# A change to a kernel

A Trainium2 kernel in raw Bass. Each change is traced through the code before it is run; then its result is given, and at the end why.

## The inputs

From the reference program:

~~~python
kernel_name = 'mk_perceiver_d1_seqx_r2_7e8c6c'
~~~

The reference program's inputs, by name, type and shape:

~~~text
x: float32 [4, 128, 1024]
ctx_2048: float32 [4, 2048, 1024]
L0_xattn_Wq: float32 [1024, 1024]
L0_xattn_bq: float32 [1024]
L0_xattn_Wkv: float32 [1024, 2048]
L0_xattn_bkv: float32 [2048]
L0_xattn_Wp: float32 [1024, 1024]
L0_xattn_bp: float32 [1024]
L0_attn_Wq: float32 [1024, 1024]
L0_attn_bq: float32 [1024]
L0_attn_Wk: float32 [1024, 1024]
L0_attn_bk: float32 [1024]
L0_attn_Wv: float32 [1024, 1024]
L0_attn_bv: float32 [1024]
L0_attn_Wo: float32 [1024, 1024]
L0_attn_bo: float32 [1024]
L0_ffn_gate_up_packed: int32 [5632, 128]
L0_ffn_gate_up_scales: float16 [8, 5632]
L0_ffn_down_packed: int32 [1024, 352]
L0_ffn_down_scales: float16 [22, 1024]
~~~

## The kernel

This version passes the check below. Parts that the changes do not touch are left out, as marked.

~~~python
from contextlib import ExitStack
import numpy as np
import concourse.bass as bass
from concourse import mybir
ALU = mybir.AluOpType
ACT = mybir.ActivationFunctionType
AX = mybir.AxisListType
F32 = mybir.dt.float32
F16 = mybir.dt.float16
U16 = mybir.dt.uint16
I32 = mybir.dt.int32
P = 128
B, S, D = 4, 128, 1024
T = B * S // P
HEADS, HD = 16, 64
KD = D // P
HALF = 512
NKV = 4 * 2048
KVT = NKV // P
X_SCALE, W_SCALE, K_SCALE = 16.0, 256.0, 64.0
UNSCALE = 1.0 / (X_SCALE * W_SCALE)
MAGIC = 1.5 * 2.0 ** 23
LEVELS = 127.0
# ... lines 24 to 26 left out
NB = 3
GROUP_ROWS = 16
GROUPS = P // GROUP_ROWS
NCH_UP, NCH = NB * WORD // 2, NB * WORD // 2 + 2 * NB
# ... lines 31 to 33 left out
PROB_UNIT = 2.0 ** 24
# ... lines 35 to 42 left out
        self.turn_sems, self.turns = [self.sem(f"turn_{n}") for n in ("turned", "hi", "lo")], 0
        self.row_added, self.rows_added = self.sem("row_added"), 0
        self.norm_sems, self.norms = [self.sem(f"norm_{n}") for n in ("steps", "var", "root", "rows")], 0
    def sem(self, name):
        return self.all.enter_context(self.nc.semaphore(name))
    def sb(self, ctx, name, shape, dt):
        return ctx.enter_context(self.nc.sbuf_tensor(name, shape, dt))
# ... lines 50 to 92 left out
class Turner:
    STEPS = 3 * T + 5
    def __init__(self, chip, ctx, banks, src, block_of, xt_hi, xt_lo, ident32, normed=None, stats=None,
# ... lines 96 to 98 left out
        self.turned, self.hi_ready, self.lo_ready = chip.turn_sems
        self.step, self.var_ready, self.root_ready, self.rows_ready = chip.norm_sems
        self.units = [(t, h) for t in range(T) for h in range(2)]
        self.first, self.norms = chip.turns * len(self.units), chip.norms
# ... lines 103 to 110 left out
    def tensor(self, pe):
        for n, (t, h) in enumerate(self.units):
            if self.normed is not None and h == 0:
                pe.wait_ge(self.rows_ready, self.norms * T + t + 1)
            if n >= len(self.banks):
                pe.wait_ge(self.lo_ready, self.first + n - len(self.banks) + 1)
# ... lines 117 to 119 left out
            last.then_inc(self.turned, 1)
    def wait_tile(self, pe, t):
        pe.wait_ge(self.lo_ready, self.first + 2 * t + 2)
# ... lines 123 to 126 left out
    def scalar(self, act):
# ... lines 128 to 130 left out
        for n, (t, h) in enumerate(self.units):
            act.wait_ge(self.turned, self.first + n + 1)
            self.nc.scalar.activation(self.xt_hi[self.part(t, h)], self.blocks(n), ACT.Copy,
                                      scale=X_SCALE).then_inc(self.hi_ready, 1)
    def vector(self, dve):
        nc = self.nc
        if self.normed is not None:
# ... lines 138 to 148 left out
            nc.vector.tensor_scalar(var, self.aggr[:, :, 1], LN_EPS, None, ALU.add).then_inc(self.var_ready, 1)
            dve.wait_ge(self.var_ready, self.norms + 1)
            rsqrt_steps(nc, dve, self.step, at + 3 * T, self.root_ready, self.norms + 1, var, root, tmp, rstd)
            for t in range(T):
                nc.vector.tensor_scalar(self.src[:, t, :], self.normed[:, t, :], self.aggr[:, t, 0:1],
                                        rstd[:, t:t + 1], ALU.subtract, ALU.mult).then_inc(self.rows_ready, 1)
        for n, (t, h) in enumerate(self.units):
            dve.wait_ge(self.hi_ready, self.first + n + 1)
# ... lines 157 to 160 left out
class WeightPanels:
    def __init__(self, chip, ctx, tag, sources, to=None):
# ... lines 163 to 165 left out
        self.summed, self.taken = chip.sem(f"{tag}_summed"), chip.sem(f"{tag}_taken")
# ... lines 167 to 180 left out
    def high(self, act, n):
        act.wait_ge(self.loaded[n % 2], 16 * (n // 2 + 1))
        if n >= 2 and self.in_ring[n]:
            act.wait_ge(self.summed, T * (n - 1))
# ... lines 185 to 191 left out
def project(chip, tag, panels, first, count, split_first, split_after, rows, addend, out, added=None, beside=None,
# ... lines 193 to 195 left out
    with ExitStack() as ctx:
# ... lines 197 to 210 left out
        def _(dve):
# ... lines 212 to 217 left out
            for n in range(count):
                for t in range(T):
                    dve.wait_ge(panels.summed, T * (first + n) + t + 1)
                    nc.vector.scalar_tensor_tensor(out=out(n, t), in0=acc[T * (n % 2) + t][:], scalar=UNSCALE,
                                                   in1=addend(n, t), op0=ALU.mult,
                                                   op1=ALU.add).then_inc(panels.taken, 1)
                    if stats is not None and n == count - 1 and t > 0:
                        dve.wait_ge(panels.taken, T * (first + n) + t)
# ... lines 226 to 228 left out
            dve.wait_ge(panels.taken, T * (first + count))
# ... lines 230 to 232 left out
        def _(pe):
            turner.tensor(pe)
            for n in range(count):
                w_hi, w_lo = panels.parts[first + n]
                pe.wait_ge(panels.lo_ready, first + n + 1)
                for t in range(T):
                    if n == 0:
                        turner.wait_tile(pe, t)
                    if n >= 2:
                        pe.wait_ge(panels.taken, T * (first + n - 2) + t + 1)
# ... lines 243 to 247 left out
                    last.then_inc(panels.summed, 1)
        @block.gpsimd
        def _(pool):
            if added is not None:
                rows_, row = added
                pool.wait_ge(chip.rows_loaded, 16 * chip.loads)
                nc.gpsimd.tensor_tensor(rows_[:], rows_[:], row.unsqueeze(1).to_broadcast((P, T, D)),
                                        ALU.add).then_inc(chip.row_added, 1)
# ... lines 256 to 262 left out
class Queries:
    def __init__(self, chip, ctx, q, exp_scale, twice):
        self.nc, self.q, self.exp_scale, self.twice = chip.nc, q, exp_scale, twice
        self.amax, self.scale, self.inv = (chip.sb(ctx, f"qq_{n}", [P, T, HEADS], F32) for n in ("amax", "scale", "inv"))
        self.magic = chip.sb(ctx, "qq_magic", [P, 1], F32)
        self.scaled, self.step = chip.sem("qq_scaled"), chip.sem("qq_steps")
    def vector(self, dve):
        nc = self.nc
        nc.vector.tensor_scalar(self.q[:], self.q[:], HD ** -0.5, None, ALU.mult).then_inc(self.scaled, 1)
# ... lines 272 to 278 left out
        nc.vector.reciprocal(self.inv[:], self.scale[:]).then_inc(self.scaled, 1)
        nc.vector.tensor_scalar(self.exp_scale[:].rearrange("p h t -> p t h"), self.scale[:], 1.0 / K_SCALE, None,
                                ALU.mult).then_inc(self.scaled, 1)
    def gpsimd(self, pool):
# ... lines 283 to 286 left out
        for t in range(T):
            nc.gpsimd.tensor_tensor(heads_of(q[:, t, :]), heads_of(q[:, t, :]), per_head(self.inv[:, t, :]),
                                    ALU.mult).then_inc(step, 1)
        pool.wait_ge(step, 1 + T)
        for t in range(T):
            nc.gpsimd.tensor_tensor(heads_of(q[:, t, :]), heads_of(q[:, t, :]), rounder, ALU.add).then_inc(step, 1)
# ... lines 293 to 298 left out
def keys_and_values(chip, ctx_d, rows, rows_loaded, w_hi, w_lo, bias, kt_d, v_d, vmax, ident16, queries, q_t, heads):
# ... lines 300 to 302 left out
    with ExitStack() as ctx:
# ... lines 304 to 306 left out
        amax, scale, inv, scale64 = (chip.sb(ctx, f"kv_{n}", [P, HEADS], F32) for n in ("amax", "scale", "inv", "sc64"))
# ... lines 308 to 315 left out
        summed, taken = chip.sem("kv_summed"), chip.sem("kv_taken")
# ... lines 317 to 331 left out
        def _(sp):
            def load(row, s):
                sp.dma_start(rows[s][:], row).then_inc(rows_loaded[s], 16)
            def turn_keys(u, s):
                sp.wait_ge(parts_ready, u + 1)
                sp.sem_inc(keys_begun, 1)
                sp.dma_start_transpose(kt[:, :, s * P:(s + 1) * P], parts[s][:].rearrange("p h c d -> p (h c d)"))\
                    .then_inc(keys_turned[s], 16)
            def store_keys(i):
                for s in range(2):
                    sp.wait_ge(keys_turned[s], 16 * (i + 1))
                    sp.sem_inc(keys_begun, 1)
                dst = kt_d[:, :, bass.ds(i * (2 * P), 2 * P)].rearrange("h p n -> p h n")
                sp.dma_start(dst, kt[:]).then_inc(k_stored, 16)
            def body(i, first, last):
# ... lines 347 to 350 left out
                if not first:
                    sp.wait_ge(k_stored, 16 * i)
                    sp.sem_inc(keys_begun, 1)
# ... lines 354 to 376 left out
        def _(pe):
# ... lines 378 to 387 left out
            def products(u, s, c):
# ... lines 389 to 392 left out
                last.then_inc(summed, 1)
# ... lines 394 to 406 left out
        def _(act):
            def rows_high(n, s, parted):
                act.wait_ge(rows_loaded[s], 16 * n + 16)
                if parted is not None:
                    act.wait_ge(summed, parted)
                nc.scalar.activation(xt_hi[s][:], rows[s][:], ACT.Copy, scale=X_SCALE).then_inc(hi_ready, 1)
# ... lines 413 to 417 left out
            def body(i, first, last):
                for s in range(2):
                    u = 2 * i + s
                    if not (last and s == 1):
                        rows_high(i + s, 1 - s, None if first and s == 0 else NC * u)
# ... lines 423 to 426 left out
                    if not first:
# ... lines 428 to 430 left out
                    if not (first and s == 0):
# ... lines 432 to 436 left out
        def _(dve):
            def rows_low(u, s):
                dve.wait_ge(hi_ready, u + 1)
                nc.vector.scalar_tensor_tensor(out=xt_lo[s][:], in0=rows[s][:], scalar=X_SCALE, in1=xt_hi[s][:],
                                               op0=ALU.mult, op1=ALU.subtract).then_inc(lo_ready, 1)
            def key_chunk(u, s, c):
                dve.wait_ge(summed, NC * u + c + 1)
                cols = slice(c * HALF, (c + 1) * HALF)
                nc.vector.scalar_tensor_tensor(out=key[s][:, cols], in0=acc[c][:], scalar=UNSCALE,
                                               in1=bias[:, cols], op0=ALU.mult, op1=ALU.add).then_inc(taken, 1)
            def quantise(u, s):
                n = STEPS * u
                dve.wait_ge(taken, NC * u + 2)
                nc.vector.tensor_reduce(amax[:], heads_of(key[s][:]), AX.X, ALU.max,
                                        apply_absolute_value=True).then_inc(step, 1)
                dve.wait_ge(step, n + 1)
                nc.vector.tensor_scalar(scale[:], amax[:], 1.0 / LEVELS, 1e-8, ALU.mult, ALU.max).then_inc(step, 1)
                dve.wait_ge(step, n + 2)
                nc.vector.reciprocal(inv[:], scale[:]).then_inc(step, 1)
                nc.vector.tensor_scalar(scale64[:], scale[:], K_SCALE, None, ALU.mult).then_inc(step, 1)
                dve.wait_ge(step, n + 4)
                nc.vector.tensor_tensor(heads_of(key[s][:]), heads_of(key[s][:]), per_head(inv[:]),
                                        ALU.mult).then_inc(step, 1)
                dve.wait_ge(step, n + 5)
                nc.vector.tensor_scalar(key[s][:], key[s][:], MAGIC, MAGIC, ALU.add, ALU.subtract).then_inc(step, 1)
                dve.wait_ge(step, n + 6)
                nc.vector.tensor_tensor(heads_of(key[s][:]), heads_of(key[s][:]), per_head(scale64[:]),
                                        ALU.mult).then_inc(int_ready, 1)
# ... lines 465 to 468 left out
            def value_chunk(u, s, c):
                dve.wait_ge(summed, NC * u + c + 1)
                cols = slice(c * HALF, (c + 1) * HALF)
                h = (c - 2) * (HALF // HD)
                nc.vector.scalar_tensor_tensor(
                    out=val[:, h:h + HALF // HD, s, :], in0=acc[c][:].rearrange("p (h d) -> p h d", d=HD),
                    scalar=UNSCALE, in1=bias[:, cols].rearrange("p (h d) -> p h d", d=HD),
                    op0=ALU.mult, op1=ALU.add).then_inc(taken, 1)
# ... lines 477 to 481 left out
            def body(i, first, last):
                for s in range(2):
# ... lines 484 to 489 left out
                    if s == 0 and not first:
# ... lines 491 to 494 left out
                    value_max(u, s, first and s == 0)
# ... lines 496 to 505 left out
class HeadLoads:
# ... lines 507 to 509 left out
        self.kt_loaded, self.v_loaded = [chip.sem(f"at_kt_loaded{j}") for j in range(2)], chip.sem("at_v_loaded")
    def place(self, chip, ctx):
        self.kt.append(chip.sb(ctx, "at_kt1", [P, NKV], F16)[:])
    def room_for_values(self, chip, ctx):
        self.v_raw = chip.sb(ctx, "at_v_raw", [P, KVT, HD], F32)[:]
    def rest(self, sp, tiles):
        at = slice(NKV * 3 // 4, tiles * P)
        sp.dma_start(self.kt[0][:, at], self.kt_d[0, :, at]).then_inc(self.kt_loaded[0], 16)
    def own_keys(self, sp, u, rows):
        sp.dma_start_transpose(self.kt[0][:, u * P:(u + 1) * P].unsqueeze(1), rows).then_inc(self.kt_loaded[0], 16)
    def keys(self, sp, head, j, quarters):
        n = NKV // 4
        for q in quarters:
            sp.dma_start(self.kt[j][:, q * n:(q + 1) * n],
                         self.kt_d[bass.ds(head, 1), :, q * n:(q + 1) * n].rearrange("a p n -> (a p) n"))\
                .then_inc(self.kt_loaded[j], 16)
    def values(self, sp, head):
        sp.dma_start(self.v_raw, self.v_d[bass.ds(head, 1)].rearrange("a p n d -> (a p) n d"))\
            .then_inc(self.v_loaded, 16)
def attend_quantised(chip, q_t, exp_scale, heads, v_scale, col, twice, o, ident32, ident16, x_d, x, stores):
    nc = chip.nc
    SLOTS = 2 * T
    SC = 1024
    CH = NKV // SC
    GB = SC // P
    EC = NKV // 2
    PAIRS = HEADS // 2
# ... lines 537 to 543 stand in the diff
    vs_spread, scales_ready = chip.sem("vs_spread"), chip.sem("vs_ready")
    q_ready, v_quantised = chip.sem("at_q_ready"), chip.sem("at_v_quant")
# ... lines 546 to 556 stand in the diff
        v_int = [v_room[:, j] for j in range(2)]
        q_pair = [chip.sb(ctx, f"at_q{j}", [P, T * P], F16) for j in range(2)]
        qs_pair = [chip.sb(ctx, f"at_qs{j}", [P, T], F32) for j in range(2)]
        vs_pair = [chip.sb(ctx, f"at_vs{j}", [P, HD], F32) for j in range(2)]
        vi_head = chip.sb(ctx, "at_vi", [P, HD], F32)
        o_pair = [chip.sb(ctx, f"at_o{j}", [P, T, HD], F32) for j in range(2)]
# ... lines 563 to 583 stand in the diff
            body(0, True, False)
            with eng.Fori(1, PAIRS - 1) as i:
                body(i, False, False)
            body(PAIRS - 1, False, True)
        @block.sync
        def _(sp):
            def turn_probabilities(g, n):
                sp.wait_ge(exp_done, EXP0 + 2 * g + 1)
                sp.sem_inc(dma_begun, 1)
# ... lines 593 to 598 stand in the diff
                    if n % T == T - 1 and not last:
                        j = n // T
                        sp.wait_ge(filled, CH * (i * SLOTS + T * (j + 1)))
                        sp.sem_inc(dma_begun, 1)
                        heads.keys(sp, 2 * i + j + 2, j, QUARTERS[0])
                    if n == 0 and not first:
                        heads.keys(sp, 2 * i + 1, 1, QUARTERS[1])
                    if n == T and not last:
                        heads.keys(sp, 2 * i + 2, 0, QUARTERS[1])
                    if n == (2 if first else 1):
                        sp.wait_ge(v_quantised, 2 * i + 1)
                        heads.values(sp, 2 * i + 1)
# ... lines 611 to 616 stand in the diff
            heads.keys(sp, 1, 1, (1, 3, 2, 0))
            each_pair(sp, body)
            sp.wait_ge(filled, CH * T * (HEADS - 1))
# ... lines 620 to 625 stand in the diff
            pool.sem_inc(o_moved, MOVED0)
            rounder = magic[:].unsqueeze(2).to_broadcast((P, KVT, HD))
            nc.gpsimd.memset(magic[:], MAGIC).then_inc(magic_set, 1)
            pool.wait_ge(magic_set, 1)
            def fetch(head, j):
                nc.gpsimd.tensor_copy(q_pair[j][:], q_t[:, bass.ds(head, 1), :].rearrange("p a n -> p (a n)"))\
                    .then_inc(q_ready, 1)
                nc.gpsimd.tensor_copy(qs_pair[j][:], exp_scale[:, bass.ds(head, 1), :].rearrange("p a n -> p (a n)"))\
                    .then_inc(q_ready, 1)
                pool.wait_ge(scales_ready, 2)
                nc.gpsimd.tensor_copy(vs_pair[j][:], v_scale[:, 0, bass.ds(head * HD, HD)]).then_inc(v_step, 1)
                nc.gpsimd.tensor_copy(vi_head[:], v_scale[:, 1, bass.ds(head * HD, HD)]).then_inc(v_step, 1)
                pool.wait_ge(v_step, 4 * head + 2)
                pool.wait_ge(v_loaded, 16 * head + 16)
                nc.gpsimd.tensor_tensor(v_raw, v_raw, vi_head[:].unsqueeze(1).to_broadcast((P, KVT, HD)),
                                        ALU.mult).then_inc(v_step, 1)
                pool.wait_ge(v_step, 4 * head + 3)
                nc.gpsimd.tensor_tensor(v_raw, v_raw, rounder, ALU.add).then_inc(v_step, 1)
                pool.wait_ge(v_step, 4 * head + 4)
# ... lines 645 to 652 stand in the diff
                for j in range(2):
                    move_out(i, j)
                    if not last:
                        fetch(2 * i + 2 + j, j)
            each_pair(pool, body)
            pool.wait_ge(o_moved, MOVED0 + HEADS)
        @block.tensor
# ... lines 660 to 668 stand in the diff
                pe.wait_ge(copied, COPIED0 + h * CH + pos - 1)
                for b in range(SC // HALF):
                    cols = slice(c * SC + b * HALF, c * SC + (b + 1) * HALF)
                    last = nc.tensor.matmul(score[pos % 2][:, b * HALF:(b + 1) * HALF], q_pair[j][:, t * P:(t + 1) * P],
                                            kt[j][:, cols], start=True, stop=True)
                last.then_inc(filled, 1)
            def turns(g, n, k):
                if k == 0:
# ... lines 677 to 684 stand in the diff
                    last = nc.tensor.transpose(turn[BANK[k]][:, b, :], prob[n % 2][1][:, at:at + P].bitcast(F16),
# ... lines 686 to 707 stand in the diff
            def inputs_ready(i, n):
                if n % T == 0:
                    k, j = n // SLOTS, (n % SLOTS) // T
                    pe.wait_ge(kt_loaded[j], (i + k) * 64 + (96, 64)[j])
                    pe.wait_ge(q_ready, 4 * (i + k) + 2 * j + 2)
            def finish_slot(i, n, c):
                ii, m = (i, n - 1) if n else (i - 1, SLOTS - 1)
                g = i * SLOTS + n - 1
# ... lines 716 to 733 stand in the diff
                for n in range(SLOTS):
                    for c in range(CH):
                        ahead, pos = (n + 1, c + AHEAD) if c + AHEAD < CH else (n + 2, c + AHEAD - CH)
                        if not (last and ahead >= SLOTS):
                            if pos == 0:
                                inputs_ready(i, ahead)
                            scores(i * SLOTS + ahead, ahead, pos)
                        if not (first and n == 0):
                            finish_slot(i, n, c)
            for k in range(KD):
                last = nc.tensor.transpose(spread[1][:, k * P:(k + 1) * P], vmax[:, k * P:(k + 1) * P], ident32[:])
            last.then_inc(vs_turned, 1)
            inputs_ready(0, 0)
            for c in range(CH + AHEAD):
                scores(c // CH, c // CH, c % CH)
                if c == 1:
                    pe.wait_ge(vs_reduced, 1)
                    for q in range(2):
                        for k in range(KD):
                            last = nc.tensor.transpose(spread[q][:, k * P:(k + 1) * P],
                                                       col[:, q, k:k + 1].to_broadcast((P, P)), ident32[:])
                        last.then_inc(vs_spread, 1)
            pe.wait_ge(scales_ready, 2)
            for i in range(PAIRS):
                body(i, i == 0, i == PAIRS - 1)
            for c in range(CH):
                finish_slot(PAIRS, 0, c)
        @block.vector
        def _(dve):
            dve.sem_inc(copied, COPIED0)
            dve.sem_inc(inv_step, INV0)
            dve.sem_inc(o_taken, TAKEN0)
            def copy(i, n, pos):
                h, c = i * SLOTS + n, ORDER[pos]
                if c in (2, 3):
# ... lines 769 to 776 stand in the diff
                nc.vector.tensor_scalar(sc[n % 2][:, c * SC:(c + 1) * SC], score[pos % 2][:], 1.0, None, ALU.mult, ALU.max,
                                        accum_out=part_max[n % 2][:, c:c + 1]).then_inc(copied, 1)
            def find_max(h, n):
                dve.wait_ge(copied, COPIED0 + (h + 1) * CH)
                nc.vector.tensor_reduce(neg_max[n % 2][:], part_max[n % 2][:], AX.X, ALU.max, negate=True)\
                    .then_inc(bias_step, 1)
            def make_bias(h, n):
                dve.wait_ge(bias_step, h + 1)
# ... lines 785 to 840 stand in the diff
                    dve.wait_ge(q_ready, 2)
                    find_max(0, 0)
                    make_bias(0, 0)
# ... lines 844 to 856 stand in the diff
            act.sem_inc(out_s, OUT0)
            for q in range(2):
                act.wait_ge(vs_spread, q + 1)
# ... lines 860 to 887 stand in the diff
def rotate(nc, pool, y, step, n, cos, sin, swapped):
    for t in range(T):
        rows = heads_of(y[:, t, :])
        pairs, out = (a.rearrange("p r (i e) -> p r i e", e=2) for a in (rows, swapped[:, t]))
        table = sin.rearrange("p (i e) -> p i e", e=2)
        for e in range(2):
            nc.gpsimd.tensor_tensor(out[:, :, :, e], pairs[:, :, :, 1 - e],
                                    table[:, :, e].unsqueeze(1).to_broadcast((P, HEADS, HD // 2)),
                                    ALU.mult).then_inc(step, 1)
    pool.wait_ge(step, n + 2 * T)
    for t in range(T):
        rows = heads_of(y[:, t, :])
        nc.gpsimd.tensor_tensor(rows, rows, cos.unsqueeze(1).to_broadcast((P, HEADS, HD)),
                                ALU.mult).then_inc(step, 1)
    pool.wait_ge(step, n + 3 * T)
    for t in range(T):
        rows = heads_of(y[:, t, :])
        nc.gpsimd.tensor_tensor(rows, rows, swapped[:, t], ALU.add).then_inc(step, 1)
    pool.wait_ge(step, n + 4 * T)
    return n + 4 * T
def attend_causal(chip, y_q, y_k, y_v, mask, o, ident32):
    nc = chip.nc
    turned, q_out, k_out = chip.sem("ca_turned"), chip.sem("ca_q_out"), chip.sem("ca_k_out")
    scored, masked, maxed = chip.sem("ca_scored"), chip.sem("ca_masked"), chip.sem("ca_maxed")
    exps_done, p_turned, p_out = chip.sem("ca_exp"), chip.sem("ca_p_turned"), chip.sem("ca_p_out")
    summed, inv_ready, o_ready = chip.sem("ca_summed"), chip.sem("ca_inv"), chip.sem("ca_o")
    HG = 4
    groups = [(t, c) for t in range(T) for c in range(HEADS // HG)]
# ... lines 916 to 918 left out
    with ExitStack() as ctx:
# ... lines 920 to 924 left out
        total = [chip.sb(ctx, f"ca_tot{j}", [P, HG], F32) for j in range(2)]
        inv = [chip.sb(ctx, f"ca_inv{j}", [P, HG], F32) for j in range(2)]
        with ExitStack() as tctx:
# ... lines 928 to 932 left out
            def _(pe):
                for n, (t, h) in enumerate(units):
# ... lines 935 to 941 left out
                    last.then_inc(turned, 1)
            @block.scalar
            def _(act):
                for n, (t, h) in enumerate(units):
                    act.wait_ge(turned, n + 1)
# ... lines 947 to 949 left out
            def _(dve):
                for n, (t, h) in enumerate(units):
                    dve.wait_ge(turned, n + 1)
# ... lines 953 to 956 left out
        turn = [chip.ps(ctx, f"ca_turn{n}", [P, HG, P], F32) for n in range(2)]
        outp = [chip.ps(ctx, f"ca_outp{n}", [P, HG, P], F32) for n in range(2)]
        block = ctx.enter_context(nc.Block())
        @block.tensor
        def _(pe):
            def scores(g):
# ... lines 963 to 965 left out
                for j in range(HG):
                    h = head_of(c, j)
                    rows, tok = slice(HD * (h % 2), HD * (h % 2) + HD), slice(t * P, (t + 1) * P)
# ... lines 969 to 971 left out
            def turns(g):
                pe.wait_ge(exps_done, HG * (g + 1))
                if g >= 2:
                    pe.wait_ge(p_out, g - 1)
                for j in range(HG):
                    last = nc.tensor.transpose(turn[g % 2][:, j, :], s[g % 2][:, j, :], ident32[:])
                last.then_inc(p_turned, 1)
            def sums(g):
                t, c = groups[g]
                pe.wait_ge(p_out, g + 1)
                if g >= 2:
                    pe.wait_ge(o_ready, g - 1)
                for j in range(HG):
                    h = head_of(c, j)
                    last = nc.tensor.matmul(outp[g % 2][:, j, 0:HD], p_t[g % 2][:, j, :], y_v[:, t, h * HD:(h + 1) * HD],
                                            start=True, stop=True)
                last.then_inc(summed, 1)
            scores(0)
            for g in range(G):
                if g + 1 < G:
                    scores(g + 1)
                turns(g)
                if g >= 1:
                    sums(g - 1)
            sums(G - 1)
        @block.vector
        def _(dve):
            def masks(g):
# ... lines 1000 to 1002 left out
                nc.vector.scalar_tensor_tensor(out=s[g % 2][:], in0=score[g % 2][:], scalar=HD ** -0.5,
                                               in1=mask[:].unsqueeze(1).to_broadcast((P, HG, P)), op0=ALU.mult,
                                               op1=ALU.add).then_inc(masked, 1)
                dve.wait_ge(masked, g + 1)
                nc.vector.tensor_reduce(neg_max[g % 2][:], s[g % 2][:], AX.X, ALU.max, negate=True).then_inc(maxed, 1)
            def outputs(g):
                t, c = groups[g]
                dve.wait_ge(summed, g + 1)
                nc.vector.reciprocal(inv[g % 2][:], total[g % 2][:]).then_inc(inv_ready, 1)
                dve.wait_ge(inv_ready, g + 1)
                nc.vector.tensor_tensor(
                    o[:, t, :].rearrange("p (c h e d) -> p c h e d", h=HG, e=2, d=HD)[:, c // 2, :, c % 2, :],
                    outp[g % 2][:, :, 0:HD], inv[g % 2][:].unsqueeze(2).to_broadcast((P, HG, HD)),
                    ALU.mult).then_inc(o_ready, 1)
# ... lines 1017 to 1025 left out
        def _(act):
            def exps(g):
                act.wait_ge(maxed, g + 1)
                if g >= 2:
                    act.wait_ge(inv_ready, g - 1)
                for j in range(HG):
                    nc.scalar.activation(s[g % 2][:, j, :], s[g % 2][:, j, :], ACT.Exp, bias=neg_max[g % 2][:, j:j + 1],
                                         accum_out=total[g % 2][:, j:j + 1]).then_inc(exps_done, 1)
            def turned_out(g):
                act.wait_ge(p_turned, g + 1)
                if g >= 2:
                    act.wait_ge(summed, g - 1)
                nc.scalar.activation(p_t[g % 2][:], turn[g % 2][:], ACT.Copy).then_inc(p_out, 1)
# ... lines 1039 to 1047 left out
class Weights:
    STEPS = 11
    def __init__(self, chip, ctx, tag, words, scale):
        self.nc, self.words, self.scale = chip.nc, words, scale
# ... lines 1052 to 1058 left out
    def make(self, dve, c, words, freed, count):
        nc, at = self.nc, self.STEPS * c
        scale = self.scale[:, c, :]
# ... lines 1062 to 1074 left out
        nc.vector.tensor_tensor(self.fine[:], scale, self.coarse[:], ALU.subtract).then_inc(self.step, 1)
# ... lines 1076 to 1079 left out
        for part, dst in ((self.coarse, self.hi), (self.fine, self.lo)):
            nc.vector.tensor_tensor(dst[c % 2][:], codes, part[:].unsqueeze(1).to_broadcast((P, WORD, HALF)),
                                    ALU.mult).then_inc(self.ready, 1)
    def wait(self, pe, c):
        pe.wait_ge(self.ready, 2 * (c + 1))
def feed_forward(chip, turning, xt_hi, xt_lo, words_d, scales_d, x, y, out_d):
# ... lines 1086 to 1094 left out
    with ExitStack() as ctx:
# ... lines 1096 to 1098 left out
        scale = chip.sb(ctx, "ff_scale", [P, NCH, HALF], F16)
# ... lines 1100 to 1110 left out
        summed, sig_ready, hid_step = chip.sem("ff_summed"), chip.sem("ff_sig"), chip.sem("ff_hid_steps")
# ... lines 1112 to 1121 left out
        def _(sp):
# ... lines 1123 to 1127 left out
            for k in range(GROUPS):
                sp.dma_start(scale[k * GROUP_ROWS:(k + 1) * GROUP_ROWS, :, :].rearrange("p c n -> p (c n)"),
                             scales_d[k].rearrange("c n -> (c n)").rearrange("(a n) -> a n", a=1)
                             .to_broadcast((GROUP_ROWS, NCH * HALF))).then_inc(raw_loaded, 16)
# ... lines 1132 to 1141 left out
        def _(pe):
            turner.tensor(pe)
            turner.wait_tile(pe, T - 1)
            for c in range(NCH_UP):
                weights.wait(pe, c)
                w_hi, w_lo = weights.hi[c % 2], weights.lo[c % 2]
                for j in range(QC):
# ... lines 1149 to 1156 left out
                    last.then_inc(summed, 1)
            for m, (half, b) in enumerate(down):
# ... lines 1159 to 1162 left out
                for t in range(T):
# ... lines 1164 to 1169 left out
                    last.then_inc(summed, 1)
        @block.vector
        def _(dve):
# ... lines 1173 to 1183 left out
            def hidden(c, j):
                dve.wait_ge(sig_ready, QC * c + j + 1)
                nc.vector.scalar_tensor_tensor(out=sig[j][:], in0=acc[j][0][:], scalar=UP_OUT, in1=sig[j][:],
                                               op0=ALU.mult, op1=ALU.mult).then_inc(hid_step, 1)
# ... lines 1188 to 1190 left out
                nc.vector.scalar_tensor_tensor(out=hid[j][:], in0=acc[j][1][:], scalar=UP_OUT * H_SCALE,
                                               in1=sig[j][:], op0=ALU.mult, op1=ALU.mult).then_inc(hid_ready, 1)
            def take(half, t):
                dve.wait_ge(summed, UP_SUMMED + T * (NB * half + NB - 1) + t + 1)
                nc.vector.tensor_scalar(y[:, t, half * HALF:(half + 1) * HALF], halves[half][t][:], DOWN_OUT, None,
                                        ALU.mult).then_inc(taken, 1)
            def finish(t):
                dve.wait_ge(squared, t + 1)
                total, var, root, tmp, rstd = (small[:, k, t:t + 1] for k in range(5))
                nc.vector.tensor_scalar(var, total, 1.0 / D, RMS_EPS, ALU.mult, ALU.add).then_inc(mean_ready, 1)
                dve.wait_ge(mean_ready, t + 1)
                rsqrt_steps(nc, dve, norm_step, 5 * t, root_ready, t + 1, var, root, tmp, rstd)
                nc.vector.scalar_tensor_tensor(out=y[:, t, :], in0=y[:, t, :], scalar=rstd, in1=x[:, t, :],
                                               op0=ALU.mult, op1=ALU.add).then_inc(out_ready, 1)
# ... lines 1205 to 1222 left out
        def _(act):
            def hidden(c, j):
                act.wait_ge(summed, QC * c + j + 1)
                if c:
                    act.wait_ge(hid_ready, QC * (c - 1) + j + 1)
                nc.scalar.activation(sig[j][:], acc[j][0][:], ACT.Sigmoid, scale=UP_OUT).then_inc(sig_ready, 1)
# ... lines 1229 to 1231 left out
            nc.scalar.activation(scale[:, 0, :], scale[:, 0, :], ACT.Copy, scale=SC_SCALE).then_inc(scaled, 1)
            turner.scalar(act)
            nc.scalar.activation(scale[:, 1:NCH, :], scale[:, 1:NCH, :], ACT.Copy, scale=SC_SCALE).then_inc(scaled, 1)
# ... lines 1235 to 1237 left out
            for t in range(T):
# ... lines 1239 to 1241 left out
                nc.scalar.activation(sq, y[:, t, :], ACT.Square, accum_out=small[:, 0, t:t + 1]).then_inc(squared, 1)
# ... lines 1243 to 1255 left out
def build(nc, a, out_d):
    chip = Chip(nc)
# ... lines 1258 to 1264 left out
    with chip.all, ExitStack() as whole:
# ... lines 1266 to 1271 left out
        with ExitStack() as cross:
# ... lines 1273 to 1277 left out
            col = chip.sb(cross, "vs_col", [P, 2, KD], F32)
# ... lines 1279 to 1343 left out
def kernel(x, ctx_2048, L0_xattn_Wq, L0_xattn_bq, L0_xattn_Wkv, L0_xattn_bkv, L0_xattn_Wp, L0_xattn_bp,
# ... lines 1345 to 1349 left out
    exps = -np.arange(0, HD, 2, dtype=np.float32) / np.float32(HD)
# ... lines 1351 to 1365 left out
    ds = np.zeros((NB * GROUPS, D), np.float16)
    ds[:INNER // P] = np.asarray(L0_ffn_down_scales)
    ds = ds.reshape(NB, GROUPS, 2, HALF).transpose(1, 2, 0, 3).reshape(GROUPS, 2 * NB, HALF)
# ... lines 1369 to 1392 left out
~~~

## The check

Each version is built for the chip and then run in the instruction-level simulator with its race detector on. The run must end, and the outputs must be finite and agree with the reference within bounds. A version can fail by a data race, a semaphore race, a deadlock, NaN or inf, wrong values, a read of memory that it has not written, or a refusal by the build. The simulator fills memory that was never written with NaN and refuses most reads of bytes that still belong to an earlier tile.

## Change 1, to the kernel above

~~~diff
--- before.py
+++ after.py
@@ -537,7 +537,8 @@
     AHEAD = 2
     LN_TOP = float(np.log(255.0))
     ORDER = (2, 3, 6, 7, 4, 0, 1, 5)
-    BANK = (0, 1, 1, 0)
+    BANK = (0, 1, 0)
+    TAIL = 3 * SC
     QUARTERS = ((1, 3), (2, 0))
     vmax = v_scale[:, 1, :]
     vs_turned, vs_step, vs_reduced = chip.sem("vs_turned"), chip.sem("vs_steps"), chip.sem("vs_reduced")
@@ -546,11 +547,12 @@
     v_step, filled, copied = chip.sem("at_v_steps"), chip.sem("at_filled"), chip.sem("at_copied")
     bias_ready, bias_step, exp_done = chip.sem("at_bias_ready"), chip.sem("at_bias_steps"), chip.sem("at_exp")
     dma_turned = [chip.sem(f"at_dma_turned{j}") for j in range(2)]
-    turned, out_v, out_s = chip.sem("at_turned"), chip.sem("at_out_vector"), chip.sem("at_out_scalar")
+    tail_turned = [chip.sem(f"at_tail_turned{j}") for j in range(2)]
+    turned, out_s, tail_summed = chip.sem("at_turned"), chip.sem("at_out_scalar"), chip.sem("at_tail_summed")
     summed, dma_summed = chip.sem("at_summed"), chip.sem("at_dma_summed")
     dma_begun, magic_set = chip.sem("at_dma_begun"), chip.sem("at_magic_set")
     inv_step, o_taken, o_moved = chip.sem("at_inv_steps"), chip.sem("at_o_taken"), chip.sem("at_o_moved")
-    COPIED0, EXP0, TURNED0, DMA0, OUT0, SUMMED0, DSUM0, INV0, TAKEN0, MOVED0 = 2, 4, 8, 16, 1, 4, 2, 4, 2, 2
+    COPIED0, EXP0, TURNED0, DMA0, OUT0, SUMMED0, DSUM0, INV0, TAKEN0, MOVED0 = 2, 4, 6, 16, 1, 3, 2, 4, 2, 2
     with ExitStack() as ctx:
         magic = chip.sb(ctx, "at_magic", [P, 1], F32)
         v_room = twice[:].rearrange("p t h c d -> p (t h c d)").rearrange("p (j k d) -> p j k d", j=2, d=HD)
@@ -563,21 +565,22 @@
         part_max = [chip.sb(ctx, f"at_pmax{j}", [P, CH], F32) for j in range(2)]
         neg_max = [chip.sb(ctx, f"at_nmax{j}", [P, 1], F32) for j in range(2)]
         bias = [chip.sb(ctx, f"at_bias{j}", [P, 1], F32) for j in range(2)]
-        part_sum = [chip.sb(ctx, f"at_psum{j}", [P, 2], F32) for j in range(2)]
-        total = [chip.sb(ctx, f"at_total{j}", [P, 1], F32) for j in range(2)]
-        inv = [chip.sb(ctx, f"at_inv{j}", [P, 1], F32) for j in range(2)]
+        part_sum = [chip.sb(ctx, f"at_psum{j}", [P, T, 2], F32) for j in range(2)]
+        total = [chip.sb(ctx, f"at_total{j}", [P, T], F32) for j in range(2)]
+        inv = [chip.sb(ctx, f"at_inv{j}", [P, T], F32) for j in range(2)]
         heads.place(chip, ctx)
         sc = [chip.sb(ctx, f"at_sc{j}", [P, NKV], F32) for j in range(2)]
         prob = [[sc[j][:].bitcast(U16)[:, at:at + EC] for at in (0, NKV)] for j in range(2)]
         heads.room_for_values(chip, ctx)
-        probt = [chip.sb(ctx, f"at_probt{k}", [P, GB, P], F16) for k in range(4)]
+        probt = [chip.sb(ctx, f"at_probt{k}", [P, GB, P], F16) for k in range(3)]
+        probt_tail = [chip.sb(ctx, f"at_probt_tail{j}", [P, GB, P], F16) for j in range(2)]
         probt_dma = [chip.sb(ctx, f"at_probt_dma{j}", [P, EC // P, P], F16) for j in range(2)]
         kt, v_raw, kt_loaded, v_loaded = heads.kt, heads.v_raw, heads.kt_loaded, heads.v_loaded
         score = [chip.ps(ctx, f"at_score{j}", [P, SC], F32) for j in range(2)]
         turn_banks = chip.ps(ctx, "at_turn", [P, 2, GB, P], F16)
         outp_banks = chip.ps(ctx, "at_outp", [P, 2, HALF], F32)
         turn = [turn_banks[:, j] for j in range(2)]
-        outp = [outp_banks[:, j] for j in range(2)]
+        outp = [outp_banks[:, j, 0:T * HD].rearrange("p (t d) -> p t d", d=HD) for j in range(2)]
         spread = [turn_banks[:].rearrange("p j b n -> p (j b n)").bitcast(F32), outp_banks[:].rearrange("p j n -> p (j n)")]
         block = ctx.enter_context(nc.Block())
         def each_pair(eng, body):
@@ -593,6 +596,12 @@
                 sp.wait_ge(dma_summed, DSUM0 + g + 1 - 2)
                 sp.sem_inc(dma_begun, 1)
                 sp.dma_start_transpose(probt_dma[n % 2][:], prob[n % 2][0].bitcast(F16)).then_inc(dma_turned[n % 2], 16)
+            def turn_tail(g, n):
+                sp.wait_ge(exp_done, EXP0 + 2 * g + 2)
+                sp.sem_inc(dma_begun, 1)
+                sp.wait_ge(tail_summed, DSUM0 + g + 1 - 2)
+                sp.sem_inc(dma_begun, 1)
+                sp.dma_start_transpose(probt_tail[n % 2][:], prob[n % 2][1][:, TAIL:].bitcast(F16)).then_inc(tail_turned[n % 2], 16)
             def body(i, first, last):
                 for n in range(SLOTS):
                     turn_probabilities(i * SLOTS + n, n)
@@ -611,6 +620,7 @@
                     if n == T + 1 and not last:
                         sp.wait_ge(v_quantised, 2 * i + 2)
                         heads.values(sp, 2 * i + 2)
+                    turn_tail(i * SLOTS + n, n)
             sp.wait_ge(*stores[1])
             heads.values(sp, 0)
             sp.wait_ge(*stores[0])
@@ -620,6 +630,7 @@
             sp.dma_start(x[:], x_d).then_inc(chip.rows_loaded, 16)
             for j in range(2):
                 sp.wait_ge(dma_turned[j], DMA0 + 16 * (HEADS * T // 2))
+                sp.wait_ge(tail_turned[j], DMA0 + 16 * (HEADS * T // 2))
             sp.wait_ge(v_loaded, 16 * HEADS)
         @block.gpsimd
         def _(pool):
@@ -645,8 +656,9 @@
                 nc.gpsimd.tensor_tensor(v_int[j], v_raw, rounder, ALU.subtract).then_inc(v_quantised, 1)
             def move_out(i, j):
                 head = 2 * i + j
-                pool.wait_ge(o_taken, TAKEN0 + i * SLOTS + T * (j + 1))
-                nc.gpsimd.tensor_copy(o[:, :, bass.ds(head * HD, HD)], o_pair[j][:]).then_inc(o_moved, 1)
+                pool.wait_ge(o_taken, TAKEN0 + head + 1)
+                nc.gpsimd.tensor_tensor(o[:, :, bass.ds(head * HD, HD)], o_pair[j][:],
+                                        vs_pair[j][:].unsqueeze(1).to_broadcast((P, T, HD)), ALU.mult).then_inc(o_moved, 1)
             fetch(0, 0)
             fetch(1, 1)
             def body(i, first, last):
@@ -660,9 +672,11 @@
         def _(pe):
             for j in range(2):
                 pe.sem_inc(dma_turned[j], DMA0)
+                pe.sem_inc(tail_turned[j], DMA0)
             pe.sem_inc(turned, TURNED0)
             pe.sem_inc(summed, SUMMED0)
             pe.sem_inc(dma_summed, DSUM0)
+            pe.sem_inc(tail_summed, DSUM0)
             def scores(h, n, pos):
                 n, c = n % SLOTS, ORDER[pos]
                 j, t = n // T, n % T
@@ -677,8 +691,6 @@
                     pe.wait_ge(exp_done, EXP0 + 2 * g + 2)
                     pe.wait_ge(out_s, OUT0 + 3 * g)
                 elif k == 2:
-                    pe.wait_ge(out_v, g + 1)
-                elif k == 3:
                     pe.wait_ge(out_s, OUT0 + 3 * g + 1)
                 for b in range(GB):
                     at = k * SC + b * P
@@ -686,22 +698,26 @@
                                                ident16[:])
                 last.then_inc(turned, 1)
             def sums(g, n, k):
-                if k == 1:
-                    pe.wait_ge(out_v, g + 1)
-                else:
-                    pe.wait_ge(out_s, OUT0 + 3 * g + (1, None, 2, 3)[k])
+                pe.wait_ge(out_s, OUT0 + 3 * g + k + 1)
                 for b in range(GB):
-                    last = nc.tensor.matmul(outp[n % 2][:, 0:HD], probt[k][:, b, :], v_int[n // T][:, EC // P + k * GB + b, :],
-                                            start=False, stop=False)
+                    last = nc.tensor.matmul(outp[n // T][:, n % T, :], probt[k][:, b, :],
+                                            v_int[n // T][:, EC // P + k * GB + b, :], start=False, stop=False)
                 last.then_inc(summed, 1)
+            def tail_sums(i, g, n):
+                pe.wait_ge(tail_turned[n % 2], DMA0 + 16 * (i * (SLOTS // 2) + n // 2 + 1))
+                for b in range(GB):
+                    last = nc.tensor.matmul(outp[n // T][:, n % T, :], probt_tail[n % 2][:, b, :],
+                                            v_int[n // T][:, 7 * GB + b, :], start=False, stop=False)
+                last.then_inc(tail_summed, 1)
             def dma_sums(i, g, n, half):
                 if half == 0:
                     if n % T == 0:
-                        pe.wait_ge(v_quantised, 2 * i + n // T + 1)
-                    pe.wait_ge(o_taken, TAKEN0 + g + 1 - 2)
+                        head = 2 * i + n // T
+                        pe.wait_ge(v_quantised, head + 1)
+                        pe.wait_ge(o_taken, TAKEN0 + head + 1 - 2)
                     pe.wait_ge(dma_turned[n % 2], DMA0 + 16 * (i * (SLOTS // 2) + n // 2 + 1))
                 for b in range(half * 2 * GB, (half + 1) * 2 * GB):
-                    last = nc.tensor.matmul(outp[n % 2][:, 0:HD], probt_dma[n % 2][:, b, :], v_int[n // T][:, b, :],
+                    last = nc.tensor.matmul(outp[n // T][:, n % T, :], probt_dma[n % 2][:, b, :], v_int[n // T][:, b, :],
                                             start=(b == 0), stop=(b == 4 * GB - 1))
                 if half == 1:
                     last.then_inc(dma_summed, 1)
@@ -716,18 +732,16 @@
                 if c == 0:
                     turns(g, m, 0)
                     turns(g, m, 1)
-                elif c == 2:
-                    turns(g, m, 2)
                 elif c == 3:
                     dma_sums(ii, g, m, 0)
                 elif c == 4:
-                    turns(g, m, 3)
+                    turns(g, m, 2)
                 elif c == 5:
                     sums(g, m, 0)
                     sums(g, m, 1)
                 elif c == 6:
                     sums(g, m, 2)
-                    sums(g, m, 3)
+                    tail_sums(ii, g, m)
                 elif c == 7:
                     dma_sums(ii, g, m, 1)
             def body(i, first, last):
@@ -769,8 +783,11 @@
                     dve.wait_ge(exp_done, EXP0 + 2 * (h - 2) + 1)
                 elif c in (6, 7):
                     dve.wait_ge(exp_done, EXP0 + 2 * (h - 2) + 2)
-                elif c in (4, 5):
-                    dve.wait_ge(turned, TURNED0 + 4 * (h - 2) + 2 * (c - 4) + 2)
+                elif c == 4:
+                    dve.wait_ge(turned, TURNED0 + 3 * (h - 2) + 2)
+                elif c == 5:
+                    dve.wait_ge(turned, TURNED0 + 3 * (h - 2) + 3)
+                    dve.wait_ge(tail_turned[n % 2], DMA0 + 16 * (i * (SLOTS // 2) + n // 2))
                 else:
                     dve.wait_ge(dma_turned[n % 2], DMA0 + 16 * (i * (SLOTS // 2) + n // 2))
                 dve.wait_ge(filled, h * CH + pos + 1)
@@ -785,56 +802,36 @@
                 j, t = (n % SLOTS) // T, n % T
                 nc.vector.tensor_scalar(bias[n % 2][:], neg_max[n % 2][:], qs_pair[j][:, t:t + 1], LN_TOP,
                                         ALU.mult, ALU.add).then_inc(bias_ready, 1)
-            def turned_out(g):
-                dve.wait_ge(turned, TURNED0 + 4 * g + 2)
-                dve.wait_ge(summed, SUMMED0 + 4 * (g - 1) + 2)
-                nc.vector.tensor_copy(probt[1][:].bitcast(U16), turn[BANK[1]][:].bitcast(U16)).then_inc(out_v, 1)
-            def total_sum(g, n):
-                dve.wait_ge(exp_done, EXP0 + 2 * g + 2)
-                nc.vector.tensor_reduce(total[n % 2][:], part_sum[n % 2][:], AX.X, ALU.add).then_inc(inv_step, 1)
-            def inverse(g, n):
-                dve.wait_ge(inv_step, INV0 + 2 * g + 1)
-                nc.vector.reciprocal(inv[n % 2][:], total[n % 2][:]).then_inc(inv_step, 1)
-            def output(i, g, n):
-                dve.wait_ge(inv_step, INV0 + 2 * g + 2)
-                dve.wait_ge(dma_summed, DSUM0 + g + 1)
-                j, t = n // T, n % T
-                if t == 0:
-                    dve.wait_ge(o_moved, 2 * i + j + 1 - 2 + MOVED0)
-                nc.vector.scalar_tensor_tensor(out=o_pair[j][:, t, :], in0=outp[n % 2][:, 0:HD], scalar=inv[n % 2][:],
-                                               in1=vs_pair[j][:], op0=ALU.mult, op1=ALU.mult).then_inc(o_taken, 1)
+            def total_sum(head, j):
+                dve.wait_ge(exp_done, EXP0 + 2 * T * (head + 1))
+                nc.vector.tensor_reduce(total[j][:], part_sum[j][:], AX.X, ALU.add).then_inc(inv_step, 1)
+            def inverse(head, j):
+                dve.wait_ge(inv_step, INV0 + 2 * head + 1)
+                nc.vector.reciprocal(inv[j][:], total[j][:]).then_inc(inv_step, 1)
+            def output(head, j):
+                dve.wait_ge(inv_step, INV0 + 2 * head + 2)
+                dve.wait_ge(dma_summed, DSUM0 + T * (head + 1))
+                dve.wait_ge(o_moved, MOVED0 + head + 1 - 2)
+                nc.vector.tensor_tensor(o_pair[j][:], outp[j], inv[j][:].unsqueeze(2).to_broadcast((P, T, HD)),
+                                        ALU.mult).then_inc(o_taken, 1)
             def body(i, first, last):
                 for n in range(SLOTS):
                     g = i * SLOTS + n
-                    before = not (first and n == 0)
                     for c in range(CH):
                         ahead, pos = (n + 1, c + AHEAD) if c + AHEAD < CH else (n + 2, c + AHEAD - CH)
                         if not (last and ahead >= SLOTS):
                             copy(i, ahead, pos)
-                        if c == 0 and not (first and n < 2):
-                            output(i if n >= 2 else i - 1, g - 2, (n - 2) % SLOTS)
-                        if c == 1 and before:
-                            turned_out(g - 1)
-                        if c == 5:
-                            biased = not (last and ahead >= SLOTS)
-                            if biased:
-                                find_max(i * SLOTS + ahead, ahead)
-                            if before:
-                                total_sum(g - 1, (n - 1) % SLOTS)
-                            if biased:
-                                make_bias(i * SLOTS + ahead, ahead)
-                        if c == 6 and before:
-                            inverse(g - 1, (n - 1) % SLOTS)
-            dve.wait_ge(vs_turned, 1)
-            nc.vector.tensor_reduce(col[:, 0, :], spread[1].rearrange("p (k n) -> p k n", n=P), AX.X, ALU.max)\
-                .then_inc(vs_step, 1)
-            dve.wait_ge(vs_step, 1)
-            nc.vector.tensor_scalar(col[:, 0, :], col[:, 0, :], 1.0 / LEVELS, 1e-8, ALU.mult, ALU.max)\
-                .then_inc(vs_step, 1)
-            dve.wait_ge(vs_step, 2)
-            nc.vector.reciprocal(col[:, 1, :], col[:, 0, :]).then_inc(vs_step, 1)
-            dve.wait_ge(vs_step, 3)
-            nc.vector.tensor_scalar(col[:, 0, :], col[:, 0, :], PROB_UNIT, None, ALU.mult).then_inc(vs_reduced, 1)
+                        done = None if n % T > 1 or first and n < 2 else 2 * i - 1 + n // T
+                        j = (n // T + 1) % 2
+                        if done is not None and n % T == 0 and c == 5:
+                            total_sum(done, j)
+                        if done is not None and n % T == 0 and c == 6:
+                            inverse(done, j)
+                        if done is not None and n % T == 1 and c == 0:
+                            output(done, j)
+                        if c == 5 and not (last and ahead >= SLOTS):
+                            find_max(i * SLOTS + ahead, ahead)
+                            make_bias(i * SLOTS + ahead, ahead)
             for c in range(CH + AHEAD):
                 copy(0, c // CH, c % CH)
                 if c == CH - 1:
@@ -844,13 +841,10 @@
             for stored, count in stores:
                 dve.wait_ge(stored, count)
             each_pair(dve, body)
-            g = HEADS * T - 1
-            output(PAIRS - 1, g - 1, SLOTS - 2)
-            turned_out(g)
-            total_sum(g, SLOTS - 1)
-            inverse(g, SLOTS - 1)
-            output(PAIRS - 1, g, SLOTS - 1)
-            dve.wait_ge(o_taken, TAKEN0 + HEADS * T)
+            total_sum(HEADS - 1, 1)
+            inverse(HEADS - 1, 1)
+            output(HEADS - 1, 1)
+            dve.wait_ge(o_taken, TAKEN0 + HEADS)
         @block.scalar
         def _(act):
             act.sem_inc(exp_done, EXP0)
@@ -860,28 +854,29 @@
                 nc.scalar.activation(v_scale[:, q, :], spread[q], ACT.Copy).then_inc(scales_ready, 1)
             for stored, count in stores:
                 act.wait_ge(stored, count)
-            def exps(g, n, e):
+            def exps(i, g, n, e):
+                j, t = n // T, n % T
                 if e == 0:
                     act.wait_ge(bias_ready, g + 1)
-                    act.wait_ge(inv_step, INV0 + 2 * (g - 2) + 1)
-                j, t = n // T, n % T
+                    if t == 0:
+                        act.wait_ge(inv_step, INV0 + 2 * (2 * i + j - 2) + 1)
                 nc.scalar.activation(prob[n % 2][e], sc[n % 2][:, e * EC:(e + 1) * EC], ACT.Exp, bias=bias[n % 2][:],
-                                     scale=qs_pair[j][:, t:t + 1], accum_out=part_sum[n % 2][:, e:e + 1])\
+                                     scale=qs_pair[j][:, t:t + 1], accum_out=part_sum[j][:, t, e:e + 1])\
                     .then_inc(exp_done, 1)
             def turned_out(g, k):
-                act.wait_ge(turned, TURNED0 + 4 * g + k + 1)
-                act.wait_ge(summed, SUMMED0 + 4 * (g - 1) + k + 1)
+                act.wait_ge(turned, TURNED0 + 3 * g + k + 1)
+                act.wait_ge(summed, SUMMED0 + 3 * (g - 1) + k + 1)
                 nc.scalar.activation(probt[k][:].bitcast(U16), turn[BANK[k]][:].bitcast(U16), ACT.Copy).then_inc(out_s, 1)
             def body(i, first, last):
                 for n in range(SLOTS):
                     g = i * SLOTS + n
-                    exps(g, n, 0)
+                    exps(i, g, n, 0)
                     if not (first and n == 0):
-                        for k in (0, 2, 3):
+                        for k in range(3):
                             turned_out(g - 1, k)
-                    exps(g, n, 1)
+                    exps(i, g, n, 1)
             each_pair(act, body)
-            for k in (0, 2, 3):
+            for k in range(3):
                 turned_out(HEADS * T - 1, k)
             act.wait_ge(out_s, OUT0 + 3 * HEADS * T)
     chip.loads += 1
~~~

### Trace

1. Hunks in order.
 - 537: `BANK` has three entries; `TAIL = 3 * SC`.
 - 546: adds `tail_turned[2]` and `tail_summed`, drops `out_v`; `TURNED0` 8→6, `SUMMED0` 4→3.
 - 563: `part_sum` is [P,T,2], `total` and `inv` are [P,T]; three `probt` plus two `probt_tail`; `outp[j]` is viewed as [P,T,HD] of bank j.
 - 593, 611, 620: SP adds `turn_tail`, its call at the end of each slot, and a final wait.
 - 645: Pool's `move_out` multiplies by `vs_pair` and waits once per head.
 - 660–716: PE presets, three turns, `tail_sums`, sums into `outp[n // T][:, n % T, :]`.
 - 769: waits of `copy` for chunks 4 and 5.
 - 785: per-head `total_sum`, `inverse`, `output`; it also deletes eleven lines from `dve.wait_ge(vs_turned, 1)` to the increment of `vs_reduced`.
 - 844: the DVE epilogue.
 - 860: ACT's `exps` takes i, and all three turns leave through ACT.

2. New presets. `TURNED0 = 6` is two slots of three turns. In the prelude, `copy` with h=0 and c=4 waits for 6 + 3·(−2) + 2 = 2, and c=5 waits for 3; the PE preset of 6 meets both. `SUMMED0 = 3`: ACT at g=0 waits for 3 − 3 + k + 1 = k + 1, at most 3. `tail_turned[j]` starts at 16 and c=5 in pair 0 with n=0 waits for 16. These counts agree.

3. The SP tail transpose. `turn_tail` waits for `exp_done` 4 + 2g + 2, so the second half of prob has been written, and for `tail_summed` 2 + g − 1. At g=0 that is 1 against a preset of 2. At g=2 it is 3, which is the completion of `tail_sums` for g=0, the earlier reader of that buffer. Source columns 3072..4095 of `prob[..][1]` give 8 blocks of 128, and `probt_tail` is [P, 8, P]. Both transposes are issued by SP, so they are one stream; the Trainium skill's DMA Bandwidth and Descriptors page puts corruption between different streams.

4. Does sharing a PSUM bank among four token tiles lose an accumulation? A head's tiles n = 0..3 all land in bank 0, at columns 64·t. `start=(b == 0)` clears the bank's written-bits, by the PSUM page of the Trainium skill. PE order for one slot is `dma_sums` half 0, `sums` 0..2, `tail_sums`, half 1, and only then the next slot's half 0. The earlier tile needs no further add when the bits go, and its data stay. The next user of the bank is head + 2, which waits `o_taken` at TAKEN0 + head + 1 − 2; for head 2 that is 3, so one `output` has completed. Closed.

5. Per-head normalisation. For pair i, n=0: `done = 2i − 1`, j = 1. For n=4: `done = 2i`, j = 0. So head 0 is totalled at n=4, c=5 with `exp_done` ≥ 4 + 8 = 12, which is eight exps. The inverse follows at c=6 and the output at n=5, c=0, waiting `dma_summed` ≥ 2 + 4 = 6. PE reaches half 1 of slot 3 at n=4, c=7, with no need of DVE's n=5 trip beyond copies already issued. The last head, 15, is handled after the loop. `inv_step` at head h is 4 + 2h + 1 and then + 2, consistent.

6. Operand legality. `output` reads one PSUM tensor and one SBUF tensor on DVE; `move_out` on Pool touches only SBUF. Both are legal. `probt` plus tail grows from four buffers to five, 2 KiB per partition; the total cannot be formed, since other allocations are left out.

7. Is the deleted block restored elsewhere? The removed lines are the `tensor_reduce` of `spread[1]` into `col[:, 0, :]`, three `vs_step` stages, the reciprocal into `col[:, 1, :]`, and `nc.vector.tensor_scalar(col[:, 0, :], ..., PROB_UNIT, ...).then_inc(vs_reduced, 1)`. No plus line in any hunk names `vs_turned`, `vs_step`, `vs_reduced` or `col`. The body of `attend_quantised` is covered by printed lines and hunks from line 537 on, and `vs_reduced` is made there by `chip.sem("vs_reduced")`. Its only increment was in the deleted block; the preset lists in the PE, DVE, Pool and ACT blocks do not name it.

8. Does a wait on it remain? The unchanged PE prelude has, at c == 1, `pe.wait_ge(vs_reduced, 1)`, followed by the transposes of `col` that increment `vs_spread`. This wait has no increment left to satisfy it.

9. Run of the prelude. PE presets its semaphores, turns `vmax` and increments `vs_turned`. After `inputs_ready(0, 0)`, `scores` at pos 0 waits `copied` ≥ 2 + 0 − 1 = 1 and pos 1 waits ≥ 2; DVE's preset of 2 meets both. `filled` becomes 2, then PE stops at `vs_reduced` ≥ 1. DVE starts directly with `copy(0, 0, 0)` and `copy(0, 0, 1)`, needing `filled` 1 and 2, and then `copy(0, 0, 2)` needs `filled` 3: it stops.

10. The other engines. ACT waits `vs_spread` ≥ 1, which PE only increments after its wait. Pool in `fetch(0, 0)` waits `scales_ready` ≥ 2, which ACT only increments after that. SP waits `exp_done` ≥ EXP0 + 1 = 5 with only the preset of 4. No engine can move; this holds on every schedule.

11. Could a different failure come sooner? `col` unwritten would be a never-written read, but PE's read of it stands behind the blocked wait. In the prelude only two score chunks and two copies run, with their waits in place. Pool's refill of `vs_pair` straight after `move_out` reads it belongs to later trips that are never reached. A build refusal for space cannot be shown from the printed lines.

12. Weighing. The deleted scale block leaves `pe.wait_ge(vs_reduced, 1)` without a producer, and PE, DVE, ACT, Pool and SP all block in the prelude of the quantised attention. That is certain on every schedule and precedes any numeric result. The forecast is a deadlock.

Verdict before the run: it deadlocks (chance of passing: 2 in 100).

### Result

The version deadlocked.

~~~text
DeadlockException: Deadlock detected!
simulate(): machine quiescent with 45 timeline(s) still parked — deadlock:
  core 0 I-10242: parked on SemWait { wait: SyncWait { sync_type: semaphore, id: 151, ant_name: Some("at_filled"), wait_mode: sem_ge_imm, wait_value: Some(3), wait_reg: None }, receive_overhead_ns: 7 }
  core 0 I-11324: parked on SemWait { wait: SyncWait { sync_type: semaphore, id: 146, ant_name: Some("vs_spread"), wait_mode: sem_ge_imm, wait_value: Some(1), wait_reg: None }, receive_overhead_ns: 8 }
  core 0 I-1855: parked on SemWait { wait: SyncWait { sync_type: semaphore, id: 155, ant_name: Some("at_exp"), wait_mode: sem_ge_imm, wait_value: Some(5), wait_reg: None }, receive_overhead_ns: 0 }
  core 0 I-2270: parked on SemWait { wait: SyncWait { sync_type: semaphore, id: 147, ant_name: Some("vs_ready"), wait_mode: sem_ge_imm, wait_value: Some(2), wait_reg: None }, receive_overhead_ns: 35 }
  core 0 I-2476: parked on SemWait { wait: SyncWait { sync_type: semaphore, id: 145, ant_name: Some("vs_reduced"), wait_mode: sem_ge_imm, wait_value: Some(1), wait_reg: None }, receive_overhead_ns: 29 }
[cut]
~~~

## Trying a fix

Steps 7 and 8 found it: `vs_reduced` stays below 1 because its only increment was deleted. PE must get `col` and that increment, so the scale block returns before DVE's first `copy`. The printed refill of `vs_pair` also needs an `o_moved` wait, since `move_out` now reads it.

~~~diff
--- before.py
+++ after.py
@@ -645,4 +645,5 @@
                     .then_inc(q_ready, 1)
                 pool.wait_ge(scales_ready, 2)
+                pool.wait_ge(o_moved, MOVED0 + head - 1)
                 nc.gpsimd.tensor_copy(vs_pair[j][:], v_scale[:, 0, bass.ds(head * HD, HD)]).then_inc(v_step, 1)
                 nc.gpsimd.tensor_copy(vi_head[:], v_scale[:, 1, bass.ds(head * HD, HD)]).then_inc(v_step, 1)
@@ -833,4 +834,14 @@
                             find_max(i * SLOTS + ahead, ahead)
                             make_bias(i * SLOTS + ahead, ahead)
+            dve.wait_ge(vs_turned, 1)
+            nc.vector.tensor_reduce(col[:, 0, :], spread[1].rearrange("p (k n) -> p k n", n=P), AX.X, ALU.max)\
+                .then_inc(vs_step, 1)
+            dve.wait_ge(vs_step, 1)
+            nc.vector.tensor_scalar(col[:, 0, :], col[:, 0, :], 1.0 / LEVELS, 1e-8, ALU.mult, ALU.max)\
+                .then_inc(vs_step, 1)
+            dve.wait_ge(vs_step, 2)
+            nc.vector.reciprocal(col[:, 1, :], col[:, 0, :]).then_inc(vs_step, 1)
+            dve.wait_ge(vs_step, 3)
+            nc.vector.tensor_scalar(col[:, 0, :], col[:, 0, :], PROB_UNIT, None, ALU.mult).then_inc(vs_reduced, 1)
             for c in range(CH + AHEAD):
                 copy(0, c // CH, c % CH)
~~~

The restored block supplies `col` and `vs_reduced`, so PE can release ACT and Pool. The added wait asks for 1 and 2 at heads 0 and 1, met by the preset of 2, and later for the move of head - 2, already issued by Pool. No buffer is added. The main risk is a race in the new tail or per-head paths, which never ran; their printed counts agree, so a pass is likely. Chance of passing: 85 in 100.

The patched version passed the check.

The run confirms that the restored block ends the deadlock, with the tail transposes and per-head outputs of the change kept; the version was not run on a chip. This cures the fault. The `o_moved` wait was never tested alone, so its need is not proven; it makes Pool's refill of `vs_pair` wait for the move of head - 2, giving up any overlap of the two. No other printed place needs mending.

## Why change 1 failed

The code alone decides the case: a wait whose semaphore has neither a preset nor an increment that can be reached never returns. Before the change, DVE ran the scale block ahead of its first copies, which met PE's wait and filled `col` before PE spread it.

A chip would hang as well: the Trainium skill's page on debugging hangs lists unsatisfiable semaphore waits as a usual cause.

The trace in hindsight. The forecast was right. Steps 7 and 8 decided it, by matching the removed increment against the wait left in PE; steps 9 and 10 then follow the block to the other engines.

One slip: step 1 says "deletes eleven lines"; the removed block has ten. The cause is unaffected.

Step 11 sets aside Pool's refill of `vs_pair` after `move_out` reads it. The failing version has no wait there; the patched version adds `pool.wait_ge(o_moved, MOVED0 + head - 1)`, which for head 2 asks for 3, the move of head 0. Both instructions run on Pool and start at the same partition, and whether the checker would object without the wait is not run. Space, left open in step 6, did not stop the build.

To carry over. When a rewrite removes a block of engine instructions, list every semaphore increment in it and look for a remaining wait on each; a wait that the presets and increments left cannot satisfy stops its engine, and every engine that waits for that one.
